# A change to a kernel

A Trainium2 kernel in raw Bass for eight cores. Each change is traced through the code before it is run; then its result is given, and at the end why.

## The inputs

From the reference program:

~~~python
kernel_name = 'mk_adj_resnorm_d1_adj_r2_81babd'
_drawn_inputs = setup_inputs
def setup_inputs(seed: int=0):
    np.random.seed(seed)
    _w = jnp.asarray
    def _rec_inputs():
        import jax
        import jax.numpy as jnp
        _gk = jax.random.key(seed)
        x = -0.000929 + 1 * jax.random.normal(jax.random.fold_in(_gk, 1), (2048, 256), jnp.float32)
        _w = (1.0 + jnp.arange(2048, dtype=jnp.float32)) ** (-0.5)
        _w = _w / _w.mean()
        _pij = jnp.clip(0.0078125 * _w[:, None] * _w[None, :], 0.0, 1.0)
        _a = jax.random.uniform(jax.random.fold_in(_gk, 2), (2048, 2048)) < _pij
        _af = _a.astype(jnp.float32)
        _af = _af * jax.random.uniform(jax.random.fold_in(_gk, 3), (2048, 2048), jnp.float32, 0.05, 5.22011)
        adj = _af
        return (x, adj)
    x, adj = _rec_inputs()
    def _L0_gnn_setup():
        import jax, jax.numpy as jnp
        import numpy as np
        N = 1024
        HID = 256
        H = 8
        key = jax.random.key(seed)
        ks = jax.random.split(key, 8)
        x = jax.random.normal(ks[0], (N, HID), dtype=jnp.float32)
        sp = jax.random.normal(ks[1], (N, N), dtype=jnp.float32)
        zero_mask = jax.random.uniform(ks[2], (N, N)) < 0.2
        spatial_encoding = jnp.where(zero_mask, 0.0, sp)
        edge_encoding = jax.random.normal(ks[3], (N, N), dtype=jnp.float32)
        s = 1.0 / np.sqrt(HID)
        Wq = jax.random.normal(ks[4], (HID, HID * H), dtype=jnp.float32) * s
        Wk = jax.random.normal(ks[5], (HID, HID * H), dtype=jnp.float32) * s
        Wv = jax.random.normal(ks[6], (HID, HID * H), dtype=jnp.float32) * s
        Wout = jax.random.normal(ks[7], (HID * H, HID), dtype=jnp.float32) * (1.0 / np.sqrt(HID * H))
        return {'x': x, 'spatial_encoding': spatial_encoding, 'edge_encoding': edge_encoding, 'Wq': Wq, 'Wk': Wk, 'Wv': Wv, 'Wout': Wout}
    _L0_gnn_all = _L0_gnn_setup()
    _L0_gnn_in = {k: v for k, v in _L0_gnn_all.items() if k in ('Wq', 'Wk', 'Wv', 'Wout')}
    del _L0_gnn_all
    return {'x': x, 'adj': adj, 'L0_gnn_Wq': _L0_gnn_in['Wq'], 'L0_gnn_Wk': _L0_gnn_in['Wk'], 'L0_gnn_Wv': _L0_gnn_in['Wv'], 'L0_gnn_Wout': _L0_gnn_in['Wout']}
def setup_inputs(seed=0):
    import zlib
    import numpy as np
    out = dict(_drawn_inputs(seed))
    spreads = {}
    factors = {}
    for name, (base, spread) in spreads.items():
        noise = np.random.default_rng([zlib.crc32(name.encode()), seed]).standard_normal(out[name].shape)
        drawn = base * np.exp(spread * noise) if base else spread * noise
        out[name] = jnp.asarray(drawn.astype(out[name].dtype))
    for name, factor in factors.items():
        out[name] = (out[name] * factor).astype(out[name].dtype)
    return out
~~~

## The kernel

This version passes the check below. Parts that the changes do not touch are left out, as marked.

~~~python
from contextlib import ExitStack
import concourse.bass as bass
from concourse import mybir
F32 = mybir.dt.float32
F32R = mybir.dt.float32r
ALU = mybir.AluOpType
ACT = mybir.ActivationFunctionType
AX = mybir.AxisListType
CORES = 8
P = 128
BANK = 512
MASKED = -1000000.0
EPS = 1e-5
def build_program(n, d, H):
    nc = bass.Bass("TRN2", target_bir_lowering=False, dynamic_dma_scratch_size=8192)
    R = n // H
    T = d // P
    ST = R // P
    CP = H // 2
    PAIRS = H // 2
    ITEMS = PAIRS * CP
    WIDE = ST * 2 * R
    HALF_SCALE = 0.5 * float(d) ** -0.5
    assert T == 2 and ST == 2 and 2 * R == BANK and 2 * d == BANK and H == CORES and CP == 4
# ... lines 25 to 29 left out
    wout = dram("wout", [H, P, T, d])
    x_t = dram("x_t", [PAIRS, P, T * 2 * R])
    x_n = dram("x_n", [PAIRS, P, 2 * ST * d])
    adj_t = dram("adj_t", [CP, P, ST * 2 * R])
# ... lines 34 to 36 left out
    def sb(name, shape, dt=F32):
        return ctx.enter_context(nc.sbuf_tensor(name, shape, dt))
    def sem(name):
        return ctx.enter_context(nc.semaphore(name))
    LOGITS = 10
    m_hi, m_lo = sb("m_hi", [P, CP, T, BANK], F32R), sb("m_lo", [P, CP, T, BANK], F32R)
    wv_hi, wv_lo = sb("wv_hi", [P, CP, T, BANK], F32R), sb("wv_lo", [P, CP, T, BANK], F32R)
    bias = sb("bias", [P, CP, WIDE])
    qk_hi, qk_lo = sb("qk_hi", [P, 2, 2, 2, R], F32R), sb("qk_lo", [P, 2, 2, 2, R], F32R)
    z_hi, z_lo = sb("z_hi", [P, 2, 2, 2, R], F32R), sb("z_lo", [P, 2, 2, 2, R], F32R)
    logits = [sb(f"logits{u}", [P, WIDE]) for u in range(LOGITS)]
    p_hi = [sb(f"p_hi{h}", [P, ST, BANK], F32R) for h in range(2)]
    p_lo = [sb(f"p_lo{h}", [P, ST, BANK], F32R) for h in range(2)]
    xa_hi, xa_lo = sb("xa_hi", [P, WIDE], F32R), sb("xa_lo", [P, WIDE], F32R)
    xb_hi, xb_lo = sb("xb_hi", [P, WIDE], F32R), sb("xb_lo", [P, WIDE], F32R)
# ... lines 52 to 62 stand in the diff
    eps, std, rstd = sb("eps", [P, 1]), sb("std", [P, ST]), sb("rstd", [P, ST])
    table_warm = sb("table_warm", [P, 2])
    wq_raw, wq_hi, wq_lo = wo_raw, wo_hi, wo_lo
    wk_raw = [raw[:, :].rearrange("p (k t e) -> p k t e", k=2, t=T) for raw in logits[LOGITS - CP:]]
# ... lines 67 to 73 stand in the diff
    wq_in, wk_in = [sem(f"wq_in{e}") for e in range(T)], [sem(f"wk_in{piece}") for piece in range(CP + 2)]
    adj_in, wv_in = [sem(f"adj_in{c}") for c in range(CP)], [sem(f"wv_in{c}") for c in range(CP)]
    xt_in, xn_in, wo_in, res_in = sem("xt_in"), sem("xn_in"), sem("wo_in"), sem("res_in")
    const_steps = sem("const_steps")
    wq_hi_ready, wq_lo_ready = sem("wq_hi_ready"), sem("wq_lo_ready")
    wk_hi_ready, wk_lo_ready = sem("wk_hi_ready"), sem("wk_lo_ready")
    filled, evicted = sem("filled"), sem("evicted")
    mk_hi_ready, q_hi_ready, z_hi_ready = sem("mk_hi_ready"), sem("q_hi_ready"), sem("z_hi_ready")
    wv_hi_ready, wv_lo_ready = sem("wv_hi_ready"), sem("wv_lo_ready")
    xt_hi_ready, xt_lo_ready = sem("xt_hi_ready"), sem("xt_lo_ready")
    xn_hi_ready, xn_lo_ready = sem("xn_hi_ready"), sem("xn_lo_ready")
    wo_hi_ready, wo_lo_ready = sem("wo_hi_ready"), sem("wo_lo_ready")
    mask_ready, bias_ready, masks_joined = sem("mask_ready"), sem("bias_ready"), sem("masks_joined")
    keep_ps, keep_ready = sem("keep_ps"), sem("keep_ready")
    max_steps = [sem(f"max_steps{h}") for h in range(2)]
    keymax_ps, rowmax_ready, maxes_ps, maxes_ready = (
        sem("keymax_ps"), sem("rowmax_ready"), sem("maxes_ps"), sem("maxes_ready"))
    shifted, last_shifted, exp_ready = sem("shifted"), sem("last_shifted"), sem("exp_ready")
# ... lines 92 to 99 stand in the diff
    stored = sem("stored")
    Z_LAG, O_LAG = CP, CP + 1
    LAST = PAIRS - 1
    BY_DVE = ITEMS - CP
    BY_POOL_TILES = 2 * BY_DVE
# ... lines 105 to 108 left out
    def fill_numbers():
# ... lines 110 to 114 left out
        for g in range(CP + 2, ITEMS - 1):
            order += [("q", g, 0), ("q", g, 1), ("s", g, 0), ("s", g, 1), ("z", g - Z_LAG, 0), ("z", g - Z_LAG, 1)]
        g = ITEMS - 1
        order += [("q", g, 0), ("q", g, 1), ("s", g, 0), ("z", g - Z_LAG, 0), ("z", g - Z_LAG, 1), ("s", g, 1)]
        for i in range(BY_DVE, ITEMS):
            order += [("z", i, 0), ("z", i, 1)]
        return {name: at for at, name in enumerate(order)}
# ... lines 122 to 136 left out
    def in_qk_home(i):
        return i in (ITEMS - 3, ITEMS - 1)
# ... lines 139 to 154 left out
    def tile_no(i, h):
        return 2 * i + h
    def logits_of(i, h):
        return logits[tile_no(i, h) % LOGITS]
    def sums_after(i):
        p, c = divmod(i, CP)
        return p * (2 * CP - 1) + 2 * c + 1
    def maxes_after(i):
        p, c = divmod(i, CP)
# ... lines 164 to 169 stand in the diff
        def load_xt(p):
            sp.dma_start(staging[:, :], x_t[p]).then_inc(xt_in, 16)
        def load_xn(p):
            sp.dma_start(staging[:, :], x_n[p]).then_inc(xn_in, 16)
# ... lines 174 to 185 left out
        def load_adj(c):
            sp.dma_start(bias[:, c, :], adj_t[c]).then_inc(adj_in[c], 16)
# ... lines 188 to 205 left out
        for p in range(1, PAIRS):
# ... lines 207 to 214 left out
            else:
                load_xn(p)
                for h in range(2 * p - 2, H):
# ... lines 218 to 223 left out
    def _(pe):
# ... lines 225 to 227 left out
        def warm_up():
            pe.wait_ge(const_steps, 2)
# ... lines 230 to 234 left out
        def stage_m(c):
            f = fill("m", c)
            claim(f, 1)
            for blocks in (slice(0, 1), slice(1, 2)) if c == 0 else (slice(0, 2),):
# ... lines 239 to 255 left out
                for e in range(T):
                    pe.wait_ge(wk_lo_ready, landed(e))
                    for t in range(T):
                        done = product(t, 0, 1, e, start=False, stop=e == T - 1)
            done.then_inc(filled, 1)
# ... lines 261 to 274 left out
        def stage_q_low(i, k):
# ... lines 276 to 278 left out
            for t in halves_of(f):
                for e in range(T):
                    done = pe.matmul(half_of(f, t), m_hi[:, c, e, k * d + t * P:k * d + (t + 1) * P],
                                     xt_cut(p, 1)[:, e, :], start=False, stop=e == T - 1)
            done.then_inc(filled, 1)
# ... lines 284 to 300 left out
        def stage_s_low(i, h):
            pe.wait_ge(evicted, fill("q", i, 1) + 1)
            for s in halves_of(fill("s", i, h)):
                for e in range(T):
                    done = s_product(i, h, s, 0, 1, e, start=False, stop=e == T - 1)
            done.then_inc(filled, 1)
# ... lines 307 to 312 left out
        def stage_z_high(i, h):
# ... lines 314 to 317 left out
            pe.wait_ge(p_hi_ready, tile_no(i, h) + 1)
            for at, t in enumerate(halves_of(f)):
                if at:
# ... lines 321 to 324 left out
        def stage_z_low(i, h):
            pe.wait_ge(p_lo_ready, tile_no(i, h) + 1)
            for t in halves_of(fill("z", i, h)):
                for s in range(ST):
                    done = z_product(i, h, t, 0, 1, s, start=False, stop=s == ST - 1)
            done.then_inc(filled, 1)
# ... lines 331 to 337 left out
        def stage_o_high(i, k):
# ... lines 339 to 341 left out
            elif c == k == 0:
                pe.wait_ge(y_added, 2 * ST * p)
# ... lines 344 to 348 left out
        def stage_o_low(i, k):
            c = i % CP
            pe.wait_ge(evicted, fill("z", i, 1) + 1)
            for t in range(T):
                for e in range(T):
                    done = o_product(i, k, t, 0, 1, e, start=False, stop=c == CP - 1 and k == 1 and e == T - 1)
            done.then_inc(o_ps, 1)
# ... lines 356 to 358 left out
        def stage_last_o(t):
            i = ITEMS - 1
# ... lines 361 to 366 left out
            for k in range(2):
                for e in range(T):
                    done = o_product(i, k, t, 0, 1, e, start=False, stop=k == 1 and e == T - 1)
            done.then_inc(o_ps, 1)
        def transpose_keymax(p, h):
            pe.wait_ge(max_steps[h], (p + 1) * STEPS)
            if h:
# ... lines 374 to 383 stand in the diff
                done = pe.transpose(ps_m[:, h * R + s * P:h * R + (s + 1) * P], keymax[h][:, s * P:(s + 1) * P],
                                    ident[:, :])
            done.then_inc(keymax_ps, 1)
        def spread_maxes(p, h):
            pe.wait_ge(rowmax_ready, 2 * p + h + 1)
            for s in range(ST):
                done = pe.transpose(ps_m[:, h * R + s * P:h * R + (s + 1) * P],
                                    rowmax[:, h, s:s + 1].to_broadcast([P, P]), ident[:, :])
# ... lines 392 to 411 stand in the diff
                             skip_group_check=True, **kw)
        def stage_y(p, h):
            pe.wait_ge(o_lo_ready, p + 1)
            pe.wait_ge(wo_lo_ready, 2 * p + h + 1)
            for s in range(ST):
                for e in range(T):
                    for a, b in ((0, 0), (0, 1), (1, 0)):
                        done = y_product(p, h, ps_o[:, h, s * d:(s + 1) * d], s, e, a, b,
                                         start=s == e == a == b == 0, stop=e == T - 1 and a == 1)
            done.then_inc(y_ps, 1)
        def last_y_product(s, h, e, a, b, **kw):
            return y_product(LAST, h, y_last(s, h), s, e, a, b, **kw)
        def stage_last_y():
# ... lines 425 to 445 stand in the diff
        stage_q(0, 0)
        stage_m(2)
        stage_q(0, 1)
# ... lines 449 to 473 left out
        for g in range(CP + 2, ITEMS - 1):
# ... lines 475 to 479 left out
            if c == 0:
                sum_probs(p - 2)
# ... lines 482 to 496 left out
        g, i = ITEMS - 1, BY_DVE - 1
        stage_q(g, 0)
        stage_o(i - 1, 0)
# ... lines 500 to 505 stand in the diff
        stage_z_low(i, 1)
        stage_s_high(g, 1)
        spread_maxes(LAST, 0)
        stage_s_low(g, 1)
        stage_o(i, 0)
        stage_o(i, 1)
        transpose_keymax(LAST, 1)
# ... lines 513 to 519 stand in the diff
        for i in range(BY_DVE + 1, ITEMS):
            for j in range(2):
                stage_z(i, j)
                stage_o(i - 1, j)
        stage_last_o(0)
        sum_probs(LAST)
# ... lines 526 to 528 left out
    def _(act):
        def cut_wq(e):
            act.wait_ge(wq_in[e], 16)
            act.activation(wq_hi[:, e, :], wq_raw[:, e, :], ACT.Copy).then_inc(wq_hi_ready, 1)
        def cut_wk(piece):
# ... lines 534 to 537 left out
            act.activation(wk_hi[c % 2][:, blocks, es], wk_raw[c][:, blocks, es], ACT.Copy).then_inc(wk_hi_ready, 1)
        def cut_m(c):
            act.wait_ge(filled, fill("m", c) + 1)
            for half, banks in parts_of(fill("m", c)):
                done = act.activation(m_hi[:, c, half, :], ps[:, banks, :], ACT.Copy, scale=HALF_SCALE)
            done.then_inc(mk_hi_ready, 1)
        def cut_wv(c):
            act.wait_ge(wv_in[c], 16)
            act.activation(wv_hi[:, c, :, :].rearrange("p t e -> p (t e)"), wv_raw[c][:, :],
                           ACT.Copy).then_inc(wv_hi_ready, 1)
        def cut_xt(p):
# ... lines 549 to 551 left out
            act.activation(xt_of(p)[0][:, :], staging[:, :], ACT.Copy).then_inc(xt_hi_ready, 1)
        def cut_xn(p):
# ... lines 554 to 558 left out
            act.activation(xa_hi[:, :], staging[:, :], ACT.Copy).then_inc(xn_hi_ready, 1)
        def cut_wo(p, h):
# ... lines 561 to 563 left out
            elif h == 0:
                act.wait_ge(y_ps, 2 * p - 1)
            elif p == LAST:
                act.wait_ge(o_ps, 2 * (ITEMS - 1))
            else:
                act.wait_ge(o_ps, 2 * CP * (p + 1))
                if p == LAST - 1:
                    act.wait_ge(filled, fill("s", ITEMS - 1, 1) + 1)
            act.activation(wo_cut(p, h, 0), wo_raw[:, :, :], ACT.Copy).then_inc(wo_hi_ready, 1)
        def cut_q(i, k):
            f = fill("q", i, k)
            act.wait_ge(filled, f + 1)
            if i >= 2:
                before = {2: 0, 3: 1, 4: 2, 5: 4}.get(i, i - 1)
                act.wait_ge(filled, fill("s", before, 1) + 1)
            for half, banks in parts_of(f):
                done = act.activation(qk_of(i)[0][:, :, half, k, :].rearrange("p h t r -> p t h r"),
                                      ps[:, banks, :].rearrange("p t (h r) -> p t h r", h=2), ACT.Copy)
            done.then_inc(q_hi_ready, 1)
        def copy_maxes(p, h):
            act.wait_ge(maxes_ps, 2 * p + h + 1)
# ... lines 585 to 590 stand in the diff
            else:
                act.wait_ge(last_shifted, tile_no(i, h) - BY_POOL_TILES + 1)
            act.activation(logits_of(i, h)[:, :], logits_of(i, h)[:, :], ACT.Exp, scale=2.0).then_inc(exp_ready, 1)
        def cut_p(i, h):
            act.wait_ge(exp_ready, tile_no(i, h) + 1)
            if i:
                act.wait_ge(filled, fill("z", i - 1, h) + 1)
            act.activation(p_hi[h][:, :, :].rearrange("p s e -> p (s e)"), logits_of(i, h)[:, :],
                           ACT.Copy).then_inc(p_hi_ready, 1)
        def cut_z(i, h):
            f = fill("z", i, h)
            act.wait_ge(filled, f + 1)
            if i > BY_DVE + 1:
                act.wait_ge(o_ps, 2 * (i - 1))
            elif 0 < i <= BY_DVE:
                act.wait_ge(o_ps, 2 * i)
            for half, banks in parts_of(f):
                done = act.activation(z_of(i)[0][:, half, :, h, :],
                                      ps[:, banks, :].rearrange("p t (k r) -> p t k r", k=2), ACT.Copy)
            done.then_inc(z_hi_ready, 1)
        def cut_o(p):
            act.wait_ge(o_ps, 2 * CP * (p + 1))
            if p == LAST - 1:
                act.wait_ge(filled, fill("s", ITEMS - 1, 1) + 1)
            act.activation(o_cut(p, 0).rearrange("p t h r -> p t (h r)"), ps_o[:, :, :],
                           ACT.Copy).then_inc(o_hi_ready, 1)
        def cut_last_o(t):
            act.wait_ge(o_ps, 2 * (ITEMS - 1) + t + 1)
            act.activation(o_cut(LAST, 0)[:, t, :, :].rearrange("p h r -> p (h r)"), ps_o[:, t, :],
                           ACT.Copy).then_inc(o_hi_ready, 1)
        for e in range(T):
# ... lines 622 to 627 stand in the diff
        cut_wq(1)
        cut_wk(2)
        cut_wk(3)
# ... lines 631 to 634 left out
        cut_q(0, 0)
        cut_wk(5)
        cut_m(2)
        cut_q(0, 1)
        cut_m(3)
        cut_wo(0, 0)
        for r in range(1, CP + 1):
            cut_q(r, 0)
            if r == 1:
                cut_xt(1)
            elif r < CP:
                cut_wv(2 * (r - 2))
            cut_q(r, 1)
            if 1 < r < CP:
                cut_wv(2 * (r - 2) + 1)
        copy_maxes(0, 0)
        cut_xn(0)
        exps(0, 0)
        cut_p(0, 0)
        copy_maxes(0, 1)
        cut_q(CP + 1, 0)
        exps(0, 1)
        cut_p(0, 1)
        cut_q(CP + 1, 1)
        cut_z(0, 0)
        cut_z(0, 1)
        exps(1, 0)
        cut_p(1, 0)
        exps(1, 1)
        cut_p(1, 1)
        cut_z(1, 0)
        for g in range(CP + 2, ITEMS - 1):
            p, c = divmod(g, CP)
            i = g - Z_LAG
            if c == 0:
                copy_maxes(p - 1, 0)
            cut_z(i - 1, 1)
            if c == 0:
                cut_q(g, 0)
                copy_maxes(p - 1, 1)
                exps(i, 0)
                cut_p(i, 0)
                cut_xn(p - 1)
                exps(i, 1)
                cut_p(i, 1)
                cut_q(g, 1)
                cut_o(p - 2)
                cut_wo(p - 2, 1)
            else:
# ... lines 684 to 686 left out
                cut_p(i, 0)
                cut_q(g, 0)
                exps(i, 1)
                cut_p(i, 1)
# ... lines 691 to 696 stand in the diff
        exps(i, 0)
        cut_p(i, 0)
        cut_q(g, 0)
# ... lines 700 to 717 stand in the diff
            cut_z(i - 1, 1)
            exps(i, 1)
            cut_p(i, 1)
            if i == BY_DVE + 1:
                cut_wo(LAST, 0)
            cut_z(i, 0)
# ... lines 724 to 734 stand in the diff
            pool.wait_ge(xt_hi_ready, p + 1)
            if p > 1:
                pool.wait_ge(max_steps[1], maxes_after(p * CP - 1))
            pool.tensor_tensor(xt_of(p)[1][:, :], staging[:, :], xt_of(p)[0][:, :],
                               ALU.subtract).then_inc(xt_lo_ready, 1)
        def cut_xn(p):
            pool.wait_ge(xn_hi_ready, p + 1)
            pool.tensor_tensor(xa_lo[:, :], staging[:, :], xa_hi[:, :], ALU.subtract).then_inc(xn_lo_ready, 1)
        def cut_wo(p, h):
            pool.wait_ge(wo_hi_ready, 2 * p + h + 1)
            pool.tensor_tensor(wo_cut(p, h, 1), wo_raw[:, :, :], wo_cut(p, h, 0),
                               ALU.subtract).then_inc(wo_lo_ready, 1)
        def cut_wv(c):
# ... lines 748 to 751 left out
            pool.tensor_tensor(wv_lo[:, c, :, :].rearrange("p t e -> p (t e)"), wv_raw[c][:, :],
                               wv_hi[:, c, :, :].rearrange("p t e -> p (t e)"),
                               ALU.subtract).then_inc(wv_lo_ready, 1)
        def make_mask(c):
            pool.wait_ge(adj_in[c], 16)
            pool.tensor_scalar(masks[c], bias[:, c, :], 0.0, None, ALU.is_equal).then_inc(mask_ready, 1)
# ... lines 758 to 772 stand in the diff
            pool.tensor_tensor(tile, tile, maxes[h][:, :].unsqueeze(1).to_broadcast([P, WIDE // R, R]),
                               ALU.subtract).then_inc(shifted, 1)
# ... lines 775 to 786 stand in the diff
                pool.tensor_tensor(total[:, :], total[:, :], prob[:, 0:BANK], ALU.add).then_inc(summed[h], 1)
                pool.wait_ge(summed[h], sums_after(i) - 1)
                pool.tensor_tensor(total[:, :], total[:, :], prob[:, BANK:WIDE], ALU.add).then_inc(summed[h], 1)
        pool.memset(ident[:, :], 0.0).then_inc(const_steps, 1)
        pool.wait_ge(const_steps, 1)
        pool.affine_select(out=ident[:, :], in_=ident[:, :], compare_op=ALU.not_equal, fill=1.0, base=0,
                           pattern=[[-1, P]], channel_multiplier=1).then_inc(const_steps, 1)
        pool.memset(eps[:, :], EPS)
        pool.memset(ones[:, :], 1.0).then_inc(const_steps, 1)
# ... lines 796 to 800 left out
        for c in range(CP):
            join_masks(c)
        for c in range(CP):
# ... lines 804 to 814 stand in the diff
            p, c = divmod(g, CP)
            i = g - Z_LAG
            shift(i, 0)
            shift(i, 1)
            if c == 1 and p > 1:
                cut_wo(p - 1, 0)
            sum_probs(i, 0)
            if c == 0:
                cut_xn(p - 1)
            sum_probs(i, 1)
            if c == 0:
                cut_wo(p - 2, 1)
# ... lines 827 to 837 stand in the diff
    @block.vector
    def _(dve):
        def cut_wq(e):
            dve.wait_ge(wq_hi_ready, e + 1)
            dve.tensor_tensor(wq_lo[:, e, :], wq_raw[:, e, :], wq_hi[:, e, :], ALU.subtract).then_inc(wq_lo_ready, 1)
        def cut_wk(piece):
            c, blocks, es = wk_pieces[piece]
            dve.wait_ge(wk_hi_ready, piece + 1)
            dve.tensor_tensor(wk_lo[c % 2][:, blocks, es], wk_raw[c][:, blocks, es], wk_hi[c % 2][:, blocks, es],
                              ALU.subtract).then_inc(wk_lo_ready, 1)
        def cut_m(c):
            dve.wait_ge(mk_hi_ready, c + 1)
            for half, banks in parts_of(fill("m", c)):
                done = dve.scalar_tensor_tensor(m_lo[:, c, half, :], ps[:, banks, :], HALF_SCALE, m_hi[:, c, half, :],
                                                ALU.mult, ALU.subtract)
            done.then_inc(evicted, 1)
        def make_bias(c):
            dve.wait_ge(mask_ready, c + 1)
            dve.scalar_tensor_tensor(bias[:, c, :], masks[c], 0.5 * MASKED, bias[:, c, :],
                                     ALU.mult, ALU.add).then_inc(bias_ready, 1)
        def make_keep():
            dve.wait_ge(keep_ps, 1)
            dve.tensor_scalar(keep[:, :], ps_m[:, 0:2 * ST].rearrange("p (s o) -> p s o", o=2)[:, :, 0],
                              2 * P - 0.5, None, ALU.is_lt).then_inc(keep_ready, 1)
        def cut_q(i, k):
            dve.wait_ge(q_hi_ready, 2 * i + k + 1)
            for half, banks in parts_of(fill("q", i, k)):
                hi, lo = (cut[:, :, half, k, :].rearrange("p h t r -> p t h r") for cut in qk_of(i))
                done = dve.tensor_tensor(lo, ps[:, banks, :].rearrange("p t (h r) -> p t h r", h=2), hi, ALU.subtract)
            done.then_inc(evicted, 1)
        def add_bias(i, h):
# ... lines 869 to 872 left out
            old = tile_no(i, h) - LOGITS
            if old >= 0:
                dve.wait_ge(summed[h], sums_after(old // 2))
                dve.wait_ge(p_lo_ready, old + 1)
            elif old >= -CP:
                dve.wait_ge(wv_lo_ready, old + CP + 1)
            new, offset = (raw.rearrange("p (s q) -> p s q", s=ST) for raw in (logits_of(i, h)[:, :], bias[:, c, :]))
            for half, banks in parts_of(f):
                done = dve.tensor_tensor(new[:, half, :], ps[:, banks, :], offset[:, half, :], ALU.add)
            done.then_inc(evicted, 1)
        def join_maxes(i, h):
            p, c = divmod(i, CP)
            new, key = logits_of(i, h), keymax[h]
            dve.wait_ge(evicted, fill("s", i, h) + 1)
            if c == 0:
                if p:
                    dve.wait_ge(keymax_ps, 2 * (p - 1) + h + 1)
                dve.tensor_tensor(key[:, :], new[:, 0:BANK], new[:, BANK:WIDE], ALU.max).then_inc(max_steps[h], 1)
            else:
                for s in range(ST):
                    dve.wait_ge(max_steps[h], p * STEPS + 2 * c - 1 + s)
                    dve.tensor_tensor(key[:, :], key[:, :], new[:, s * BANK:(s + 1) * BANK],
                                      ALU.max).then_inc(max_steps[h], 1)
            if c == CP - 1:
                dve.wait_ge(max_steps[h], (p + 1) * STEPS - 1)
# ... lines 898 to 911 stand in the diff
            dve.tensor_tensor(p_lo[h][:, :, :].rearrange("p s e -> p (s e)"), logits_of(i, h)[:, :],
                              p_hi[h][:, :, :].rearrange("p s e -> p (s e)"),
                              ALU.subtract).then_inc(p_lo_ready, 1)
        def cut_z(i, h):
            dve.wait_ge(z_hi_ready, 2 * i + h + 1)
            for half, banks in parts_of(fill("z", i, h)):
                hi, lo = (cut[:, half, :, h, :] for cut in z_of(i))
                done = dve.tensor_tensor(lo, ps[:, banks, :].rearrange("p t (k r) -> p t k r", k=2), hi, ALU.subtract)
            done.then_inc(evicted, 1)
        def cut_o(p):
            dve.wait_ge(o_hi_ready, p + 1)
            hi, lo = (o_cut(p, part).rearrange("p t h r -> p t (h r)") for part in range(2))
            dve.tensor_tensor(lo, ps_o[:, :, :], hi, ALU.subtract).then_inc(o_lo_ready, 1)
        def cut_last_o(t):
            dve.wait_ge(o_hi_ready, LAST + t + 1)
            hi, lo = (o_cut(LAST, part)[:, t, :, :].rearrange("p h r -> p (h r)") for part in range(2))
            dve.tensor_tensor(lo, ps_o[:, t, :], hi, ALU.subtract).then_inc(o_lo_ready, 1)
        def sum_probs(i, h):
            total, prob = p_sum[h], logits_of(i, h)
            dve.wait_ge(exp_ready, tile_no(i, h) + 1)
            dve.wait_ge(summed[h], sums_after(i - 1))
            dve.tensor_tensor(total[:, :], total[:, :], prob[:, 0:BANK], ALU.add).then_inc(summed[h], 1)
            dve.wait_ge(summed[h], sums_after(i) - 1)
            dve.tensor_tensor(total[:, :], total[:, :], prob[:, BANK:WIDE], ALU.add).then_inc(summed[h], 1)
        def join_sums(p):
            for h in range(2):
# ... lines 938 to 943 stand in the diff
                dve.wait_ge(weight_ready, p)
            dve.reciprocal(rdenom[:, :, :].rearrange("p h s -> p (h s)"),
                           ps_m[:, 0:4 * ST].rearrange("p (s o) -> p s o", o=2)[:, :, 0]).then_inc(rdenom_ready, 1)
        def make_weights(p):
            dve.wait_ge(rdenom_ready, p + 1)
            if p:
                dve.wait_ge(y_added, 2 * ST * p)
            dve.tensor_tensor(weight[:, :, :], rdenom[:, :, :], keep[:, :].unsqueeze(1).to_broadcast([P, 2, ST]),
                              ALU.mult).then_inc(weight_ready, 1)
        def add_head(p, h):
            for s in range(ST):
                if p == h == 0:
                    dve.wait_ge(res_in, 16)
                else:
                    dve.wait_ge(y_added, ST * (2 * p + h - 1) + s + 1)
                dve.wait_ge(y_ps, 2 * p + h + 1)
                dve.wait_ge(weight_ready, p + 1)
# ... lines 961 to 986 stand in the diff
        cut_wk(0)
        cut_wq(1)
        cut_wk(1)
# ... lines 990 to 994 left out
        cut_q(0, 0)
# ... lines 996 to 998 left out
        cut_q(0, 1)
        make_bias(1)
        cut_m(3)
        for r in range(1, CP + 1):
            cut_q(r, 0)
# ... lines 1004 to 1009 left out
            cut_q(r, 1)
# ... lines 1011 to 1013 left out
            join_maxes(r - 1, 1)
            if r == 1:
                make_bias(3)
# ... lines 1017 to 1026 stand in the diff
        cut_p(1, 0)
        join_maxes(CP, 1)
        cut_p(1, 1)
        add_bias(CP + 1, 0)
# ... lines 1031 to 1033 left out
        cut_z(1, 0)
        for g in range(CP + 2, ITEMS - 1):
            p, c = divmod(g, CP)
            i = g - Z_LAG
# ... lines 1038 to 1043 stand in the diff
                make_weights(p - 2)
            cut_q(g, 1)
            cut_p(i, 0)
            if c == 0:
                cut_o(p - 2)
            cut_p(i, 1)
            if c == CP - 1:
                join_sums(p - 1)
# ... lines 1052 to 1056 left out
            else:
                add_bias(g, 1)
                add_head(p - 2, 0)
                join_maxes(g, 0)
                add_head(p - 2, 1)
                join_maxes(g, 1)
            if c == CP - 1:
                reduce_maxes(p, 0)
            cut_z(i, 0)
# ... lines 1066 to 1105 stand in the diff
        cut_last_o(1)
        normalise()
    ctx.close()
    return nc
def kernel(x, adj, L0_gnn_Wq, L0_gnn_Wk, L0_gnn_Wv, L0_gnn_Wout):
# ... lines 1111 to 1114 left out
    H = wq.shape[1] // d
    R, T, CP, ST, PAIRS = n // H, d // P, H // 2, n // H // P, H // 2
    lay = np.ascontiguousarray
    shared = {
        "wk_t": lay(wk.reshape(d, CP, 2, T, P).transpose(1, 4, 2, 3, 0)),
        "wv": lay(wv.reshape(T, P, CP, 2 * d).transpose(2, 1, 0, 3).reshape(CP, P, T * 2 * d)),
        "wout": lay(wout.reshape(H, T, P, d).transpose(0, 2, 1, 3)),
        "x_t": lay(x.reshape(PAIRS, 2, R, T, P).transpose(0, 4, 3, 1, 2).reshape(PAIRS, P, T * 2 * R)),
# ... lines 1123 to 1125 left out
    for b in range(CORES):
        rows = adj[b::H]
        in_maps.append(dict(
            shared,
            wq_t=lay(wq[:, b * d:(b + 1) * d].reshape(d, T, P).transpose(2, 1, 0)),
            adj_t=lay(rows.reshape(R, ST, P, CP, 2).transpose(3, 2, 1, 4, 0).reshape(CP, P, ST * 2 * R)),
            x_res=lay(x[b::H].reshape(ST, P, d).transpose(1, 0, 2)),
        ))
    nc = build_program(n, d, H)
    r = run_bass_kernel_spmd(nc, in_maps, core_ids=list(range(CORES)))
    outs = [r.results[b]["out"].transpose(1, 0, 2).reshape(R, d) for b in range(CORES)]
    return lay(np.stack(outs, axis=1).reshape(n, d))
~~~

## The check

Each version is built for the chip and then run in the instruction-level simulator with its race detector on. The run must end, and the outputs must be finite and agree with the reference within bounds. A version can fail by a data race, a semaphore race, a deadlock, NaN or inf, wrong values, a read of memory that it has not written, or a refusal by the build. The simulator fills memory that was never written with NaN and refuses most reads of bytes that still belong to an earlier tile.

## Change 1, to the kernel above

~~~diff
--- before.py
+++ after.py
@@ -52,11 +52,11 @@
     staging, wo_raw = sb("staging", [P, WIDE]), sb("wo_raw", [P, T, d])
     wo_hi, wo_lo = sb("wo_hi", [P, T, d], F32R), sb("wo_lo", [P, T, d], F32R)
     acc = sb("acc", [P, ST, d])
-    den_hi, den_lo = sb("den_hi", [P, 2, R], F32R), sb("den_lo", [P, 2, R], F32R)
     keymax = [sb(f"keymax{h}", [P, BANK]) for h in range(2)]
     maxes = [sb(f"maxes{h}", [P, R]) for h in range(2)]
     rowmax = sb("rowmax", [P, 2, ST])
     p_sum = [sb(f"p_sum{h}", [P, BANK]) for h in range(2)]
+    den_hi, den_lo, ones_r = sb("den_hi", [P, 2, R], F32R), sb("den_lo", [P, 2, R], F32R), sb("ones_r", [P, 2], F32R)
     ident, ones = sb("ident", [P, P]), sb("ones", [P, 2])
     keep, rdenom, weight = sb("keep", [P, ST]), sb("rdenom", [P, 2, ST]), sb("weight", [P, 2, ST])
     stats, moments = sb("stats", [P, ST, 6]), sb("moments", [P, ST, 2])
@@ -67,7 +67,7 @@
     wv_raw = logits[LOGITS - CP:]
     wk_hi, wk_lo = ([cut[:, :, :].rearrange("p k (t e) -> p k t e", t=T) for cut in cuts] for cuts in (p_hi, p_lo))
     masks = [wv_lo[:, c, :, :].rearrange("p t e -> p (t e)") for c in range(CP)]
-    all_masked = p_sum[1]
+    all_masked = den_hi[:, :, :].rearrange("p h r -> p (h r)")
     ps = ctx.enter_context(nc.psum_tensor("ps_ring", [P, 5, BANK], F32))
     ps_m = ctx.enter_context(nc.psum_tensor("ps_misc", [P, BANK], F32))
     ps_o = ctx.enter_context(nc.psum_tensor("ps_o", [P, 2, BANK], F32))
@@ -92,8 +92,9 @@
     summed = [sem(f"summed{h}") for h in range(2)]
     p_hi_ready, p_lo_ready = sem("p_hi_ready"), sem("p_lo_ready")
     o_ps, o_hi_ready, o_lo_ready = sem("o_ps"), sem("o_hi_ready"), sem("o_lo_ready")
-    sums_joined, denom_ps, rdenom_ready, weight_ready = (
-        sem("sums_joined"), sem("denom_ps"), sem("rdenom_ready"), sem("weight_ready"))
+    sums_joined, den_hi_ready, den_lo_ready = sem("sums_joined"), sem("den_hi_ready"), sem("den_lo_ready")
+    ones_ready, denom_ps, rdenom_ready, weight_ready = (
+        sem("ones_ready"), sem("denom_ps"), sem("rdenom_ready"), sem("weight_ready"))
     y_ps, y_added = sem("y_ps"), sem("y_added")
     stats_ready, moments_ready, std_ready, rstd_ready, normed = (
         sem("stats_ready"), sem("moments_ready"), sem("std_ready"), sem("rstd_ready"), sem("normed"))
@@ -164,6 +165,8 @@
         return p * STEPS + 2 * c + (2 if c == CP - 1 else 1)
     def y_last(s, h):
         return ps[:, 2 * s + h, 0:d]
+    def last_y_no(s, h):
+        return 2 * LAST + 2 * s + h
     block = ctx.enter_context(nc.Block())
     @block.sync
     def _(sp):
@@ -374,10 +377,12 @@
                 pe.wait_ge(rowmax_ready, 2 * p + 1)
                 if p == 0:
                     pe.wait_ge(maxes_ready, 1)
+                elif p == LAST:
+                    pe.wait_ge(last_shifted, 1)
             elif p:
                 pe.wait_ge(maxes_ready, 2 * p)
                 if p > 1:
-                    pe.wait_ge(rdenom_ready, p - 1)
+                    pe.wait_ge(rdenom_ready, p if p == LAST else p - 1)
             else:
                 pe.wait_ge(keep_ready, 1)
             for s in range(ST):
@@ -392,20 +397,23 @@
             done.then_inc(maxes_ps, 1)
         def count_masked():
             pe.wait_ge(masks_joined, 2 * CP - 1)
-            pe.wait_ge(const_steps, 3)
+            pe.wait_ge(ones_ready, 1)
             for s in range(ST):
                 for k in range(2):
                     done = pe.matmul(ps_m[:, 2 * s:2 * s + 2], all_masked[:, k * R + s * P:k * R + (s + 1) * P],
-                                     ones[:, :], start=k == 0, stop=k == 1)
+                                     ones_r[:, :], start=k == 0, stop=k == 1)
             done.then_inc(keep_ps, 1)
         def sum_probs(p):
-            pe.wait_ge(sums_joined, 2 * (p + 1))
-            pe.wait_ge(maxes_ready, min(2 * p + 4, H))
+            pe.wait_ge(den_lo_ready, p + 1)
+            pe.wait_ge(maxes_ready, min(2 * p + 4, H - 2))
+            if p == LAST:
+                pe.wait_ge(last_shifted, 2 * CP)
             for h in range(2):
                 for s in range(ST):
                     at = 2 * (ST * h + s)
-                    done = pe.matmul(ps_m[:, at:at + 2], p_sum[h][:, s * P:(s + 1) * P], ones[:, :],
-                                     start=True, stop=True)
+                    for den in (den_hi, den_lo):
+                        done = pe.matmul(ps_m[:, at:at + 2], den[:, h, s * P:(s + 1) * P], ones_r[:, :],
+                                         start=den is den_hi, stop=den is den_lo)
             done.then_inc(denom_ps, 1)
         def y_product(p, h, y, s, e, a, b, **kw):
             return pe.matmul(y, o_cut(p, a)[:, e, h, s * P:(s + 1) * P], wo_cut(p, h, b)[:, e, :],
@@ -425,21 +433,25 @@
             pe.wait_ge(wo_lo_ready, H)
             pe.wait_ge(evicted, fill("z", ITEMS - 1, 1) + 1)
             pe.wait_ge(o_hi_ready, LAST + 1)
-            for h in range(2):
-                for s in range(ST):
+            for s in range(ST):
+                for h in range(2):
                     for b in range(2):
                         last_y_product(s, h, 0, 0, b, start=b == 0, stop=False)
             pe.wait_ge(o_lo_ready, LAST + 1)
-            for h in range(2):
-                for s in range(ST):
+            for s in range(ST):
+                for h in range(2):
                     last_y_product(s, h, 0, 1, 0, start=False, stop=False)
             pe.wait_ge(o_hi_ready, LAST + 2)
             for h in range(2):
-                for s in range(ST):
-                    for b in range(2):
-                        last_y_product(s, h, 1, 0, b, start=False, stop=False)
-                    pe.wait_ge(o_lo_ready, LAST + 2)
-                    last_y_product(s, h, 1, 1, 0, start=False, stop=True).then_inc(y_ps, 1)
+                for b in range(2):
+                    last_y_product(0, h, 1, 0, b, start=False, stop=False)
+            pe.wait_ge(o_lo_ready, LAST + 2)
+            for h in range(2):
+                last_y_product(0, h, 1, 1, 0, start=False, stop=True).then_inc(y_ps, 1)
+            for h in range(2):
+                for b in range(2):
+                    last_y_product(1, h, 1, 0, b, start=False, stop=False)
+                last_y_product(1, h, 1, 1, 0, start=False, stop=True).then_inc(y_ps, 1)
         warm_up()
         stage_m(0)
         stage_m(1)
@@ -500,6 +512,7 @@
         stage_q(g, 1)
         stage_o(i - 1, 1)
         stage_s(g, 0)
+        sum_probs(LAST - 1)
         stage_z(i, 0)
         stage_z_high(i, 1)
         transpose_keymax(LAST, 0)
@@ -513,7 +526,6 @@
         stage_z_high(BY_DVE, 0)
         spread_maxes(LAST, 1)
         stage_z_low(BY_DVE, 0)
-        sum_probs(LAST - 1)
         stage_y(LAST - 1, 0)
         stage_y(LAST - 1, 1)
         stage_z(BY_DVE, 1)
@@ -585,6 +597,15 @@
             if p:
                 act.wait_ge(shifted, tile_no(p * CP - 1, h) + 1)
             act.activation(maxes[h][:, :], ps_m[:, h * R:(h + 1) * R], ACT.Copy).then_inc(maxes_ready, 1)
+        def cut_sums(p):
+            act.wait_ge(sums_joined, 2 * (p + 1))
+            if p:
+                act.wait_ge(denom_ps, p)
+            else:
+                act.wait_ge(keep_ps, 1)
+            for h in range(2):
+                done = act.activation(den_hi[:, h, :], p_sum[h][:, 0:R], ACT.Copy)
+            done.then_inc(den_hi_ready, 1)
         def exps(i, h):
             if tile_no(i, h) < BY_POOL_TILES:
                 act.wait_ge(shifted, tile_no(i, h) + 1)
@@ -622,6 +643,7 @@
             act.dma_start(wq_raw[:, e, :], wq_t[:, e, :]).then_inc(wq_in[e], 16)
         act.wait_ge(const_steps, 3)
         act.activation(table_warm[:, :], ones[:, :], ACT.Exp)
+        act.activation(ones_r[:, :], ones[:, :], ACT.Copy).then_inc(ones_ready, 1)
         cut_wk(0)
         cut_wq(0)
         cut_wk(1)
@@ -691,6 +713,7 @@
                 cut_q(g, 1)
             if c == CP - 1:
                 cut_xt(p + 1)
+                cut_sums(p - 1)
             cut_z(i, 0)
         g, i = ITEMS - 1, BY_DVE - 1
         cut_z(i - 1, 1)
@@ -700,18 +723,17 @@
         exps(i, 1)
         cut_p(i, 1)
         cut_q(g, 1)
+        cut_sums(LAST - 1)
         cut_z(i, 0)
         cut_xn(LAST)
         cut_z(i, 1)
-        copy_maxes(LAST, 0)
         exps(BY_DVE, 0)
         cut_p(BY_DVE, 0)
         cut_o(LAST - 1)
         cut_wo(LAST - 1, 1)
-        copy_maxes(LAST, 1)
-        cut_z(BY_DVE, 0)
         exps(BY_DVE, 1)
         cut_p(BY_DVE, 1)
+        cut_z(BY_DVE, 0)
         for i in range(BY_DVE + 1, ITEMS):
             exps(i, 0)
             cut_p(i, 0)
@@ -724,11 +746,13 @@
         act.wait_ge(const_steps, 3)
         act.activation(table_warm[:, :], ones[:, :], ACT.Sqrt)
         cut_z(ITEMS - 1, 1)
+        cut_sums(LAST)
         cut_wo(LAST, 1)
         for t in range(T):
             cut_last_o(t)
-        act.wait_ge(moments_ready, ST)
-        act.activation(std[:, :], moments[:, :, 1], ACT.Sqrt, bias=eps[:, :]).then_inc(std_ready, 1)
+        for s in range(ST):
+            act.wait_ge(moments_ready, s + 1)
+            act.activation(std[:, s:s + 1], moments[:, s, 1:2], ACT.Sqrt, bias=eps[:, :]).then_inc(std_ready, 1)
     @block.gpsimd
     def _(pool):
         def cut_xt(p):
@@ -758,15 +782,17 @@
         def join_masks(c):
             pool.wait_ge(mask_ready, c + 1)
             if c == 0:
-                pool.tensor_tensor(all_masked[:, :], masks[c][:, 0:BANK], masks[c][:, BANK:WIDE],
+                pool.tensor_tensor(all_masked, masks[c][:, 0:BANK], masks[c][:, BANK:WIDE],
                                    ALU.mult).then_inc(masks_joined, 1)
             else:
                 for s in range(ST):
                     pool.wait_ge(masks_joined, 2 * c - 1 + s)
-                    pool.tensor_tensor(all_masked[:, :], all_masked[:, :], masks[c][:, s * BANK:(s + 1) * BANK],
+                    pool.tensor_tensor(all_masked, all_masked, masks[c][:, s * BANK:(s + 1) * BANK],
                                        ALU.mult).then_inc(masks_joined, 1)
         def shift(i, h):
             pool.wait_ge(maxes_ready, 2 * (i // CP) + h + 1)
+            if i == 1:
+                pool.wait_ge(shifted, 2)
             if h == 0 and i > 1 and i % CP:
                 pool.wait_ge(max_steps[1], maxes_after(i + Z_LAG - 1))
             tile = logits_of(i, h)[:, :].rearrange("p (k q) -> p k q", q=R)
@@ -775,12 +801,12 @@
         def sum_probs(i, h):
             p, c = divmod(i, CP)
             total, prob = p_sum[h], logits_of(i, h)
+            if i >= BY_DVE:
+                pool.wait_ge(p_lo_ready, tile_no(i, h) + 1)
             pool.wait_ge(exp_ready, tile_no(i, h) + 1)
             if c == 0:
                 if p:
-                    pool.wait_ge(denom_ps, p)
-                else:
-                    pool.wait_ge(keep_ps, 1)
+                    pool.wait_ge(den_lo_ready, p)
                 pool.tensor_tensor(total[:, :], prob[:, 0:BANK], prob[:, BANK:WIDE], ALU.add).then_inc(summed[h], 1)
             else:
                 pool.wait_ge(summed[h], sums_after(i - 1))
@@ -804,11 +830,12 @@
             cut_wv(c)
         shift(0, 0)
         cut_xn(0)
-        shift(0, 1)
+        pool.wait_ge(shifted, 2)
         sum_probs(0, 0)
-        sum_probs(0, 1)
+        pool.wait_ge(p_lo_ready, 2)
         shift(1, 0)
         shift(1, 1)
+        sum_probs(0, 1)
         sum_probs(1, 0)
         sum_probs(1, 1)
         for g in range(CP + 2, ITEMS):
@@ -827,11 +854,13 @@
             if c == CP - 1 and p < LAST:
                 cut_xt(p + 1)
         cut_xn(LAST)
+        sum_probs(BY_DVE, 0)
         cut_wo(LAST - 1, 1)
-        sum_probs(BY_DVE, 0)
         sum_probs(BY_DVE, 1)
         for i in range(BY_DVE + 1, ITEMS):
             sum_probs(i, 0)
+            if i < ITEMS - 1:
+                sum_probs(i, 1)
             if i == BY_DVE + 1:
                 cut_wo(LAST, 0)
         cut_wo(LAST, 1)
@@ -898,14 +927,20 @@
                 dve.tensor_tensor(key[:, 0:R], key[:, 0:R], key[:, R:BANK], ALU.max).then_inc(max_steps[h], 1)
         def reduce_maxes(p, h):
             dve.wait_ge(keymax_ps, 2 * p + h + 1)
-            if h:
+            if h and p < LAST:
                 dve.wait_ge(maxes_ready, 2 * p + 1)
             dve.tensor_reduce(rowmax[:, h, :], ps_m[:, h * R:(h + 1) * R].rearrange("p (s k) -> p s k", s=ST), AX.X,
                               ALU.max).then_inc(rowmax_ready, 1)
+        def shift_second():
+            dve.wait_ge(maxes_ready, 2)
+            dve.wait_ge(shifted, 1)
+            tile = logits_of(0, 1)[:, :].rearrange("p (k q) -> p k q", q=R)
+            dve.tensor_tensor(tile, tile, maxes[1][:, :].unsqueeze(1).to_broadcast([P, WIDE // R, R]),
+                              ALU.subtract).then_inc(shifted, 1)
         def shift(i, h):
-            dve.wait_ge(maxes_ready, 2 * (i // CP) + h + 1)
+            dve.wait_ge(maxes_ps, 2 * LAST + (1 if tile_no(i, h) == BY_POOL_TILES else 2))
             tile = logits_of(i, h)[:, :].rearrange("p (k q) -> p k q", q=R)
-            dve.tensor_tensor(tile, tile, maxes[h][:, :].unsqueeze(1).to_broadcast([P, WIDE // R, R]),
+            dve.tensor_tensor(tile, tile, ps_m[:, h * R:(h + 1) * R].unsqueeze(1).to_broadcast([P, WIDE // R, R]),
                               ALU.subtract).then_inc(last_shifted, 1)
         def cut_p(i, h):
             dve.wait_ge(p_hi_ready, tile_no(i, h) + 1)
@@ -938,6 +973,11 @@
                 total = p_sum[h]
                 dve.wait_ge(summed[h], sums_after(CP * p + CP - 1))
                 dve.tensor_tensor(total[:, 0:R], total[:, 0:R], total[:, R:BANK], ALU.add).then_inc(sums_joined, 1)
+        def cut_sums(p):
+            dve.wait_ge(den_hi_ready, p + 1)
+            for h in range(2):
+                done = dve.tensor_tensor(den_lo[:, h, :], p_sum[h][:, 0:R], den_hi[:, h, :], ALU.subtract)
+            done.then_inc(den_lo_ready, 1)
         def invert_sums(p):
             dve.wait_ge(denom_ps, p + 1)
             if p:
@@ -961,26 +1001,23 @@
                 dve.scalar_tensor_tensor(acc[:, s, :], ps_o[:, h, s * d:(s + 1) * d], weight[:, h, s:s + 1],
                                          acc[:, s, :], ALU.mult, ALU.add).then_inc(y_added, 1)
         def add_last(s, h):
-            done = 2 * ST * LAST
-            dve.wait_ge(y_ps, 2 * LAST + 2 * h + s + 1)
+            dve.wait_ge(y_ps, last_y_no(s, h) + 1)
             dve.wait_ge(weight_ready, LAST + 1)
-            dve.wait_ge(y_added, done + s + 1 if h else done)
+            dve.wait_ge(y_added, 2 * ST * LAST + (2 * s + 1 if h else 0))
             dve.scalar_tensor_tensor(acc[:, s, :], y_last(s, h), weight[:, h, s:s + 1],
                                      acc[:, s, :], ALU.mult, ALU.add).then_inc(y_added, 1)
         def normalise():
-            for h in range(2):
-                for s in range(ST):
+            for s in range(ST):
+                for h in range(2):
                     add_last(s, h)
-            for s in range(ST):
-                dve.wait_ge(y_added, 2 * ST * LAST + ST + s + 1)
+                dve.wait_ge(y_added, 2 * ST * LAST + 2 * (s + 1))
                 dve.bn_stats(stats[:, s, :], acc[:, s, :]).then_inc(stats_ready, 1)
-            for s in range(ST):
                 dve.wait_ge(stats_ready, s + 1)
                 dve.bn_aggr(moments[:, s, :], stats[:, s, :]).then_inc(moments_ready, 1)
-            dve.wait_ge(std_ready, 1)
-            dve.reciprocal(rstd[:, :], std[:, :]).then_inc(rstd_ready, 1)
-            dve.wait_ge(rstd_ready, 1)
             for s in range(ST):
+                dve.wait_ge(std_ready, s + 1)
+                dve.reciprocal(rstd[:, s:s + 1], std[:, s:s + 1]).then_inc(rstd_ready, 1)
+                dve.wait_ge(rstd_ready, s + 1)
                 dve.tensor_scalar(acc[:, s, :], acc[:, s, :], moments[:, s, 0:1], rstd[:, s:s + 1],
                                   ALU.subtract, ALU.mult).then_inc(normed, 1)
         cut_wq(0)
@@ -1017,10 +1054,11 @@
         add_bias(CP, 0)
         reduce_maxes(0, 1)
         add_bias(CP, 1)
+        shift_second()
+        cut_q(CP + 1, 0)
         cut_p(0, 0)
-        cut_q(CP + 1, 0)
+        cut_p(0, 1)
         cut_q(CP + 1, 1)
-        cut_p(0, 1)
         cut_z(0, 0)
         join_maxes(CP, 0)
         cut_z(0, 1)
@@ -1038,6 +1076,8 @@
             if c == 0:
                 reduce_maxes(p - 1, 1)
             cut_z(i - 1, 1)
+            if c == 0:
+                cut_sums(p - 2)
             cut_q(g, 0)
             if c == 0:
                 invert_sums(p - 2)
@@ -1066,40 +1106,42 @@
         g, i = ITEMS - 1, BY_DVE - 1
         cut_z(i - 1, 1)
         cut_q(g, 0)
+        join_sums(LAST - 1)
         cut_q(g, 1)
+        cut_sums(LAST - 1)
         cut_p(i, 0)
         cut_p(i, 1)
         add_bias(g, 0)
+        invert_sums(LAST - 1)
         join_maxes(g, 0)
         cut_z(i, 0)
         reduce_maxes(LAST, 0)
-        join_sums(LAST - 1)
         cut_z(i, 1)
         shift(BY_DVE, 0)
         add_bias(g, 1)
         join_maxes(g, 1)
         cut_p(BY_DVE, 0)
         reduce_maxes(LAST, 1)
+        make_weights(LAST - 1)
         cut_o(LAST - 1)
         shift(BY_DVE, 1)
         shift(BY_DVE + 1, 0)
-        invert_sums(LAST - 1)
-        make_weights(LAST - 1)
+        add_head(LAST - 1, 0)
+        cut_p(BY_DVE, 1)
         cut_z(BY_DVE, 0)
-        cut_p(BY_DVE, 1)
-        add_head(LAST - 1, 0)
         add_head(LAST - 1, 1)
         for i in range(BY_DVE + 1, ITEMS):
             cut_p(i, 0)
             shift(i, 1)
             cut_z(i - 1, 1)
-            cut_p(i, 1)
             if i + 1 < ITEMS:
                 shift(i + 1, 0)
+            cut_p(i, 1)
             cut_z(i, 0)
-            sum_probs(i, 1)
+        sum_probs(ITEMS - 1, 1)
+        join_sums(LAST)
         cut_z(ITEMS - 1, 1)
-        join_sums(LAST)
+        cut_sums(LAST)
         cut_last_o(0)
         invert_sums(LAST)
         make_weights(LAST)
~~~

### Trace

1. The hunks, in order.
 - `den_hi`/`den_lo` move and `ones_r` [P,2] F32R is added.
 - `all_masked` becomes a view of `den_hi` instead of `p_sum[1]`.
 - Semaphores `den_hi_ready`, `den_lo_ready` and `ones_ready` are added, and `last_y_no`.
 - PE `transpose_keymax`, `count_masked` and `sum_probs` get new waits and F32R operands. `stage_last_y` runs by s. `sum_probs(LAST - 1)` moves ahead of `stage_z(i, 0)`.
 - ACT gets `cut_sums` and `ones_r`, loses both `copy_maxes(LAST, *)`, moves `cut_z(BY_DVE, 0)`, and computes `std` by s.
 - Pool: `shift(0, 1)` goes to DVE, sums are reordered, and `sum_probs(13..14, 1)` arrive.
 - DVE gets `shift_second`, a `shift` that reads `ps_m`, `cut_sums`, a new tail order and `normalise` by s.

2. Constants: n=2048, d=256, H=8, R=256, CP=4, PAIRS=4, LAST=3, ITEMS=16, BY_DVE=12, BY_POOL_TILES=24. Growth is about 8 bytes. The printed tiles sum to roughly 215.7 KB against 224 KiB less the 8192 scratch, which is 221,184. The slack is about 5 KiB, so space closes.

3. `all_masked` in `den_hi`: is it still read when `den_hi` is rewritten? Pool writes it with `masks_joined`; PE waits 7 and signals `keep_ps`. ACT `cut_sums(0)` does `act.wait_ge(keep_ps, 1)` before its first write. Masks are 0/1, so F32R loses nothing. `ones_r` is written by ACT after `const_steps` 3, and PE waits `ones_ready` 1 first. Both matmul operands are F32R. Whether omitted lines alias `den_hi` is not shown; the printed waits of `cut_wo` and `cut_o` point to z/qk homes instead.

4. Does dropping `keep_ps` from Pool `sum_probs(0, h)` expose `p_sum[1]`? It no longer holds the mask, so its first write has no earlier reader. Closed.

5. The den chain. DVE `join_sums(p)` raises `sums_joined` to 2p+2. ACT copies `p_sum[h][:, 0:R]` after that and after `denom_ps` p, so PE has read the old `den_hi` and `den_lo`. DVE waits `den_hi_ready` p+1, writes `den_lo` and signals. PE waits `den_lo_ready` p+1. Pool's next group waits `den_lo_ready` p before overwriting `p_sum`, by which time both readers are done. Calls: ACT g=7, 11, tail, end; DVE g=8, 12, tail, end. That is four each, in order. Each PE column pair is hi with start, then lo; groups close one after another, and the Trainium skill's PSUM page says a later start clears bits, not data. The sum is right.

6. Can DVE `cut_sums(0)` at g=8 deadlock? It follows DVE `cut_z(3, 1)`. PE `sum_probs(0)` waits `maxes_ready` 4, whose fourth increment ACT makes after its own `cut_z(3, 1)`. So that fill already precedes `sum_probs(0)` on PE, and the new wait closes no cycle.

7. `shift_second`. Pool `shift(0, 0)` gives `shifted` 1; DVE waits 1 and gives 2; Pool waits 2 before `shift(1, 0)` gives 3. The increments are totally ordered. DVE also waits `maxes_ready` 2, from ACT `copy_maxes(0, 1)`, which precedes ACT `cut_q(5, 0)`. Previously DVE `cut_q(5, 0)` needed that too. `cut_p(0, 0)` on DVE now comes after it: might PE do z(0,0) before `spread_maxes(0, 1)`? PE lines there are omitted; ACT cuts q(5,0) and q(5,1) before z(0,0), and q(5,0) lies behind `copy_maxes(0, 1)`, so no printed line puts the z fill first. DVE `cut_p(0, 1)` before `cut_q(5, 1)` matches ACT's order. Pool's `p_lo_ready` 2 then comes from it. `add_bias(5, 1)` needs `summed[1]` 1 from Pool, behind only `shift(1, *)`, which waits on maxima already copied.

8. Tail, group 2 sums. DVE `join_sums(2)` waits for sums of item 11. Pool needs `exps(11, 1)`; ACT reaches it after `cut_q(15, 0)`, whose fill and s(14,1) are already issued. DVE cut q(15,0) before blocking. ACT `cut_sums(2)` follows `cut_q(15, 1)`, whose PE fill needs z(10,1) evicted, already done. DVE `cut_sums(2)` follows; PE `sum_probs(2)` gets `den_lo_ready` 3 and `maxes_ready` min(8,6)=6. With only three groups copied, `maxes_ready` ends at 6, so no wait asks for 8. DVE `invert_sums(2)` reads and gives `rdenom_ready` 3, which `transpose_keymax(3, 0)` awaits before rewriting `ps_m`. No cycle.

9. Does DVE `shift` reading `ps_m` collide with PE? The skill's PSUM page makes any two engines in one bank × quadrant an error.
 - `shift(12, 0)` waits `maxes_ps` 7. PE's next write, `transpose_keymax(3, 1)`, waits `last_shifted` 1.
 - `reduce_maxes(3, 1)` waits `keymax_ps` 8, after which PE writes only on `rowmax_ready` 8.
 - The other seven shifts wait `maxes_ps` 8. The next PE write, `sum_probs(3)`, waits `last_shifted` 8 = 2·CP.
 Region h=0 keeps its data while h=1 is rewritten. Only one PSUM tensor input is used. Every pair is ordered.

10. Does PE's wait on `shift(12, 0)` hang? That DVE line needs `cut_z(11, 1)`, filled by `stage_z_low(i, 1)` earlier on PE. `exps(12, 0)` waits `last_shifted` 1, as it did. Closed.

11. DVE `add_head(2, 0)` now precedes `cut_p(12, 1)`. It needs `y_ps` 5; PE `stage_y(2, 0)` follows z(12,0), which needs `p_lo_ready` 25 (already given), and precedes `stage_z(BY_DVE, 1)`. `stage_y(2, 1)` needs Pool `cut_wo(2, 1)`, now behind `sum_probs(12, 0)`, which waits only 25 counts. `weight_ready` 3 was made earlier. Progress holds.

12. Final sums: Pool does (13,0), (13,1), (14,0), (14,1), (15,0); DVE does (15,1), waiting `summed[1]` through item 14. Pool's `p_lo_ready` 28 comes from `cut_p(13, 1)`, which needs no Pool sum; ACT `cut_wo(LAST, 0)` waits `y_ps` 5. `join_sums(3)` needs (15,0), behind p_lo 31, already issued.

13. Last output. Order (0,0), (0,1), (1,0), (1,1) gives `y_ps` 7..10, matching `last_y_no + 1`. `add_last` waits 12, 13, 12, 15; `normalise` waits 14 and 16. DVE reads bank 0 or 1 while PE writes 2 or 3. Each bank has one start and one stop. `stats`, `moments`, `std` and `rstd` are chained by s on disjoint columns.

14. The riskiest new access is DVE `shift` reading `ps_m`, closed by `last_shifted` 1 and 8 on PE. The omitted PE order around z(0,0) leaves a small doubt. The forecast is a pass.

Verdict before the run: it passes the check (chance of passing: 84 in 100).

### Result

The version passed the check.

## Why change 1 passed

A near version deadlocked:

~~~text
DeadlockException: Deadlock detected!
simulate(): machine quiescent with 5 timeline(s) still parked — deadlock:
  Core 0: DVE is stuck at I-3865 (EventSemaphore, just before kernel.py:932): maxes_ready (Sem148) is 6 and must be >= 7. Everything found on this core that adds to it has run; ACT I-2767 (Activation, kernel.py:599) is the last in program order.
  Core 0: ACT is stuck at I-2885 (EventSemaphore, just before kernel.py:614): last_shifted (Sem150) is 1 and must be >= 2. DVE I-3873 (TensorTensor, kernel.py:943) would add 1, but comes 8 instructions after I-3865, where DVE is stuck; 6 more instructions would add to it.
[cut]
~~~

From that version to this one:

~~~diff
--- before.py
+++ after.py
@@ -928,5 +928,5 @@
         def reduce_maxes(p, h):
             dve.wait_ge(keymax_ps, 2 * p + h + 1)
-            if h:
+            if h and p < LAST:
                 dve.wait_ge(maxes_ready, 2 * p + 1)
             dve.tensor_reduce(rowmax[:, h, :], ps_m[:, h * R:(h + 1) * R].rearrange("p (s k) -> p s k", s=ST), AX.X,
~~~

It holds because every `maxes_ready` wait was brought into line with the removal of both `copy_maxes(LAST, *)`. Three groups of two copies leave the count at 6, and nothing adds more. The line most easily missed is in `reduce_maxes`: its old `if h:` asks for `2 * p + 1`, which is 7 at p = 3. The new `if h and p < LAST:` skips that wait; the other printed waits ask at most 6, as in `min(2 * p + 4, H - 2)` and `transpose_keymax`.

The near version kept `if h:`. Its message shows DVE stuck with `maxes_ready` at 6 and at least 7 needed, everything that adds to it having run. ACT waits for `last_shifted` 2, which only `shift(BY_DVE, 1)` gives, behind the stuck DVE wait. The rule is from the code and the message: a wait above the sum of all increments never ends.

The skipped wait had held DVE's read of the second half of `ps_m` until ACT had copied the first half out of the same bank. In the last group ACT makes no such copy: DVE itself reads `ps_m`, and `pe.wait_ge(last_shifted, 1)` holds PE's `transpose_keymax(LAST, 1)` until the first shift is done; `last_shifted` 8 holds `sum_probs(LAST)`. The skill's PSUM page makes two engines in one bank and quadrant at the same time an error; a chip was not run.

The trace in hindsight. The forecast was right. Steps 8 and 9 decided it: `maxes_ready` ends at 6, and `reduce_maxes(3, 1)` waits `keymax_ps` 8. But step 8 ruled out only a demand for 8, not the 7 that hung the near version.

Step 7: "behind only `shift(1, *)`" is false: `sum_probs(0, 0)` and the `p_lo_ready` 2 wait stand ahead too.

Step 11: "waits only 25 counts" is false: c is 0 and p is 3, so `den_lo_ready` 3 is also awaited.

Step 12: "which needs no Pool sum" is false: on DVE `cut_p(13, 1)` stands behind `add_head(2, 1)`, which needs `stage_y(2, 1)` and so Pool's `cut_wo(2, 1)`, issued after `sum_probs(12, 0)`. That sum comes before the `p_lo_ready` 28 wait on Pool, so no cycle follows.

Step 1: `transpose_keymax` gets new waits but no F32R operands; only `count_masked` and `sum_probs` get those.

Step 13: "reads bank 0 or 1 while PE writes 2 or 3" is false: bank 0 can be read while PE writes 1, and 2 while it writes 3; the banks still differ.

Steps 3, 7 and 8 rested partly on left-out lines; the pass settles those doubts for the simulator.

To carry over. When a change removes some of a semaphore's increments, recompute its final total and check every remaining wait on it at the last loop index, on all engines, including waits in helpers that the change otherwise leaves alone.
